# A change to a kernel

A Trainium2 kernel in raw Bass. Each change is traced through the code before it is run; then its result is given, and at the end why.

## The inputs

From the reference program:

~~~python
kernel_name = 'mk_perceiver_d1_seqx_r4_f0b60f'
~~~

The reference program's inputs, by name, type and shape:

~~~text
x: float32 [64, 32, 256]
ctx_768: float32 [64, 257, 192]
L0_xattn_Wq: float32 [256, 256]
L0_xattn_bq: float32 [256]
L0_xattn_Wk: float32 [192, 256]
L0_xattn_bk: float32 [256]
L0_xattn_Wv: float32 [192, 256]
L0_xattn_bv: float32 [256]
L0_xattn_Wo: float32 [256, 256]
L0_xattn_bo: float32 [256]
L0_attn_Wr: float32 [256, 2]
L0_attn_br: float32 [2]
L0_attn_step_bias: float32 [3]
L0_attn_ln1_g: float32 [256]
L0_attn_ln1_b: float32 [256]
L0_attn_ln2_g: float32 [256]
L0_attn_ln2_b: float32 [256]
L0_attn_ls1: float32 [256]
L0_attn_ls2: float32 [256]
L0_attn_Wqkv: float32 [256, 768]
L0_attn_Wout: float32 [256, 256]
L0_attn_Wgate: float32 [256, 256]
L0_attn_Win_ssm: float32 [256, 512]
L0_attn_conv_w: float32 [256, 1, 4]
L0_attn_conv_b: float32 [256]
L0_attn_Wout_ssm: float32 [256, 256]
L0_attn_Wg: float32 [256, 8]
L0_attn_W1: float32 [8, 256, 512]
L0_attn_W2: float32 [8, 512, 256]
L0_attn_W3: float32 [8, 256, 512]
L0_ffn_Wr: float32 [256, 8]
L0_ffn_br: float32 [8]
L0_ffn_W1: float32 [8, 256, 1024]
L0_ffn_b1: float32 [8, 1024]
L0_ffn_W2: float32 [8, 1024, 256]
L0_ffn_b2: float32 [8, 256]
~~~

## The kernel

This version passes the check below. Parts that the changes do not touch are left out, as marked.

~~~python
from contextlib import ExitStack
import numpy as np
import concourse.bass as bass
from concourse import mybir
F32 = mybir.dt.float32
I32 = mybir.dt.int32
U32 = mybir.dt.uint32
F32R = mybir.dt.float32r
ALU = mybir.AluOpType
ACT = mybir.ActivationFunctionType
AXX = mybir.AxisListType.X
P = 128
B, L, D = 64, 32, 256
S, DC = 257, 192
H, HD = 16, 16
N = B * L
T = N // P
SE = S + 1
G = 4
CLAMP = 10000.0
SCALE = HD ** -0.5
EPS = 1e-5
class Mem:
    def __init__(self, nc, st, clear=False):
        self.nc, self.st, self.sems = nc, st, []
# ... lines 26 to 30 left out
    def sb(self, name, shape, dt=F32):
        return self.st.enter_context(self.nc.sbuf_tensor(name, shape, dt))
    def ps(self, name, shape, dt=F32):
        return self.st.enter_context(self.nc.psum_tensor(name, shape, dt))
    def sem(self, name):
        self.sems.append(self.nc.alloc_semaphore(name))
        return self.sems[-1]
# ... lines 38 to 40 left out
        self.loaded = mem.sem(pre + "loaded")
# ... lines 42 to 45 left out
        self.total = 16 * len(self.loads)
    def load(self, sp):
        for dst, src in self.loads:
# ... lines 49 to 67 left out
    for _ in range(n):
# ... lines 69 to 84 left out
    src = qs[:, :, bass.ds(b * L, L)].unsqueeze(2).to_broadcast([P, 2, 2, L])
# ... lines 86 to 94 left out
        ident = p.sb("qa_ident", [P, P])
        wq = p.sb("qa_wq", [P, 2, D])
        bq = p.sb("qa_bq", [P, 2])
        stats = p.sb("qa_stats", [P, T, 6])
        mv = p.sb("qa_mv", [P, T, 2])
        ve = p.sb("qa_ve", [P, T])
        rt = p.sb("qa_rt", [P, T])
        rs = p.sb("qa_rs", [P, T])
        tmp = p.sb("qa_tmp", [P, T])
        xn = p.sb("qa_xn", [P, 2, 4, D])
        xnT = p.sb("qa_xnT", [P, 2, 2, 4 * P])
        tp = p.ps("qa_tp", [P, 2, 2, 4 * P])
# ... lines 107 to 109 left out
        step = p.sem("qa_step")
        stats_ready = p.sem("qa_stats_ready")
        mv_ready = p.sem("qa_mv_ready")
        var_ready = p.sem("qa_var_ready")
        sqrt_ready = p.sem("qa_sqrt_ready")
        xn_ready = p.sem("qa_xn_ready")
        tp_ready = p.sem("qa_tp_ready")
# ... lines 117 to 119 left out
        block = st.enter_context(nc.Block(no_gpsimd_drain=True))
# ... lines 121 to 161 left out
            def variances(h):
                for t in range(HT * h, HT * h + HT):
                    dve.wait_ge(stats_ready, t + 1)
                    dve.bn_aggr(mv[:, t, :], stats[:, t, :]).then_inc(mv_ready, 1)
                dve.wait_ge(mv_ready, HT * h + HT)
                dve.tensor_scalar(ve[:, HT * h:HT * h + HT], mv[:, HT * h:HT * h + HT, 1], EPS, None, ALU.add).then_inc(var_ready, 1)
            def scales(h):
                g = slice(HT * h, HT * h + HT)
                dve.wait_ge(sqrt_ready, h + 1)
                rsqrt_refined(dve, rt[:, g], rs[:, g], tmp[:, g], step, 5 * h, ve[:, g])
# ... lines 172 to 178 left out
            def store_turned(c):
                if c >= 2:
                    dve.wait_ge(qp_ready, 2 * c - 2)
                for k in range(2):
                    dve.wait_ge(tp_ready, 2 * c + k + 1)
                    dve.tensor_copy(xnT[:, c % 2, k, :], tp[:, c % 2, k, :]).then_inc(xnT_ready, 1)
# ... lines 185 to 202 left out
            def root(h):
                g = slice(T // 2 * h, T // 2 * h + T // 2)
                act.wait_ge(var_ready, h + 1)
                act.activation(rt[:, g], ve[:, g], ACT.Sqrt).then_inc(sqrt_ready, 1)
# ... lines 207 to 232 left out
            def turn(c):
                if c >= 2:
                    pe.wait_ge(xnT_ready, 2 * c - 2)
                pe.wait_ge(xn_ready, 4 * c + 4)
                for k in range(2):
                    for j in range(4):
                        mm = pe.transpose(tp[:, c % 2, k, P * j:P * j + P], xn[:, c % 2, j, P * k:P * k + P], ident[:])
                    mm.then_inc(tp_ready, 1)
# ... lines 241 to 297 left out
        ident = w["c_ident"]
# ... lines 299 to 301 left out
        vb = p.sb("xa_vb", [P, 4, G * HD])
# ... lines 303 to 307 left out
        total = p.sb("xa_total", [P, 2, G])
# ... lines 309 to 332 left out
        v_ready = p.sem("xa_v_ready")
        q_ready = o["q_ready"]
        s_ready = p.sem("xa_s_ready")
# ... lines 336 to 350 left out
        oT_stored = p.sem("xa_oT_stored")
# ... lines 352 to 356 left out
        block = st.enter_context(nc.Block(no_gpsimd_drain=True))
# ... lines 358 to 419 left out
            def turn(b, par, h):
                pe.wait_ge(exp_ready, b * 4 + (2 * h + 2))
                pe.wait_ge(pT_ready, b * 2 + h)
                for g in (2 * h, 2 * h + 1):
                    for t in range(2):
                        c = (2 * (g % 2) + t) * P
                        mm = pe.transpose(ptp[:, c:c + P], pr[:, par, g, P * t:P * t + P], ident[:])
                mm.then_inc(ptp_ready, 1)
# ... lines 428 to 691 left out
class Link:
    def __init__(self, eng, sem, base=0):
        self.eng, self.sem, self.base, self.n = eng, sem, base, 0
    def __call__(self, ins):
        self.n += 1
        ins.then_inc(self.sem, 1)
        self.eng.wait_ge(self.sem, self.base + self.n)
def refine(dve, link, ve, rt, rs, tmp):
    link(dve.reciprocal(rs, rt))
    link(dve.tensor_tensor(tmp, rs, rs, ALU.mult))
    link(dve.scalar_tensor_tensor(out=tmp, in0=tmp, scalar=-0.5, in1=ve, op0=ALU.mult, op1=ALU.mult))
    link(dve.scalar_tensor_tensor(out=rs, in0=tmp, scalar=1.5, in1=rs, op0=ALU.add, op1=ALU.mult))
# ... lines 704 to 714 left out
        wo, g1, b1, ident = w["Wo"], w["g1"], w["b1"], rc["ident"]
        first = p.sb("mg_first", [P, 1])
        stats = p.sb("mg_stats", [P, T, 6])
        mv = p.sb("mg_mv", [P, T, 2])
        ve = p.sb("mg_ve", [P, 2, T])
        rt = p.sb("mg_rt", [P, 2, T])
        rs = p.sb("mg_rs", [P, 2, T])
        tmp = p.sb("mg_tmp", [P, 2, T])
        shift = p.sb("mg_shift", [P, 2, T])
        xh = idle.rearrange("p a (b d) -> p (a b) d", d=D)
        xo = banks[:].rearrange("p s (t d) -> p s t d", t=2)
        tp = p.ps("mg_tp", [P, 2, 2, GT * P])
        xd_ready = p.sem("mg_xd_ready")
        xa_ready = p.sem("mg_xa_ready")
# ... lines 729 to 731 left out
        var_ready = p.sem("mg_var_ready")
        sqrt_ready = p.sem("mg_sqrt_ready")
        shift_ready = p.sem("mg_shift_ready")
        hd_ready = p.sem("mg_hd_ready")
        ha_ready = p.sem("mg_ha_ready")
        tp_ready = p.sem("mg_tp_ready")
        nT_stored = p.sem("mg_nT_stored")
        step = p.sem("mg_step")
        block = st.enter_context(nc.Block(no_gpsimd_drain=True))
# ... lines 741 to 749 left out
        def _(sp):
            for i in range(NG):
                sp.wait_ge(x1_ready, 2 * i + 2)
                sp.dma_start(base[:, GT * i:GT * i + GT, :], xs[:, GT * i:GT * i + GT, :]).then_inc(base_written[i], 16)
                if i == 0:
                    load_early(sp)
        @block.gpsimd
        def _(pool):
            for i in range(NG):
                pool.wait_ge(base_written[i], 16)
                if i == 0:
                    pool.wait_ge(xa_ready, XA)
                pool.wait_ge(xd_ready, GT * i + GT - XA)
                pool.dma_start(base[:, GT * i:GT * i + GT, :], xin[:, GT * i:GT * i + GT, :], accum_op=ALU.add
                               ).then_inc(base_added, 16)
# ... lines 765 to 839 left out
            def root(h):
                g = slice(HT * h, HT * h + HT)
                act.wait_ge(var_ready, 2 * h + 2)
                act.activation(rt[:, :, g], ve[:, :, g], ACT.Sqrt).then_inc(sqrt_ready, 1)
# ... lines 844 to 846 left out
            def store_turned(i):
                for k in range(2):
                    act.wait_ge(tp_ready, 2 * i + k + 1)
                    act.activation(nT[:, k, GT * P * i:GT * P * i + GT * P], tp[:, i % 2, k, :], ACT.Identity,
                                   bias=b1[:, k:k + 1], scale=g1[:, k:k + 1]).then_inc(nT_stored, 1)
# ... lines 852 to 895 left out
        xb = p.ps("ss_xb", [P, 2, V2])
        gb = p.ps("ss_gb", [P, 2, 512])
# ... lines 898 to 920 left out
        block = st.enter_context(nc.Block(no_gpsimd_drain=True))
# ... lines 922 to 925 left out
        def _(sp):
            load_early(sp)
# ... lines 928 to 1049 left out
def add_share(pool, base, share, i):
    g = slice(GT * i, GT * i + GT)
    return pool.dma_start(base[0:N, :].rearrange("(p t) d -> p t d", p=P)[:, g, :], share[:, g, :], accum_op=ALU.add)
def self_attention_weights(io, m, rc, mw):
    w = Early(m, "aw_")
    w.add("c_mask4", [P, 4], (whole, io["c_mask4"]))
    w.tensors.update(c_ident=rc["ident"], ls1=mw["ls1"])
    for name, n in (("Wqk2", 2 * D), ("Wv2", D)):
        w.add(name, [P, 2, n], (whole, by_rows(io[name])))
    w.add("Wout2", [P, 2, D], *[(quadrant(i), io["Wout2"].rearrange("(i k p) m -> i p k m", i=4, k=2)[i]) for i in range(4)])
# ... lines 1060 to 1066 stand in the diff
        ident, mask4 = w["c_ident"], w["c_mask4"]
        wqk, wv, wout = w["Wqk2"], w["Wv2"], w["Wout2"]
        qkT = p.sb("sa_qkT", [P, 2, 4, P])
        kbd = idle[:, 0:T // 2, :].rearrange("p (s b) (h c) -> p s b h c", s=2, h=2)
# ... lines 1071 to 1077 left out
        qkb = p.ps("sa_qkb", [P, 4, P])
        vb = p.ps("sa_vb", [P, 512])
        sb_ = p.ps("sa_sb", [P, 2, 512])
# ... lines 1081 to 1086 stand in the diff
        S_ = {n: p.sem("sa_" + n) for n in names.split()}
        (qk_ready, v_ready, s_ready, pt_ready, pv_ready, out_ready, qk_stored, k_ready,
         va_placed, vd_placed, mx_ready, es_ready, exp_ready, sm_ready, ri_ready, p_ready, pT_stored, oT_stored,
         a1_ready, xb_ready, stats_ready, vbd_zeroed, sg_ready) = S_.values()
        block = st.enter_context(nc.Block(no_gpsimd_drain=True))
        def tiles(eng, step):
            for t in range(-1, T + 2):
                step(t, t % 2)
        def there(t, back):
            return not isinstance(t, int) or 0 <= t - back < T
        def placed(j, par):
# ... lines 1098 to 1106 stand in the diff
                        pe.wait_ge(qk_stored, t + 1)
                    for c in range(4):
                        for k in range(2):
                            mm = pe.matmul(qkb[:, c, :], wqk[:, k, P * c:P * c + P],
# ... lines 1111 to 1114 left out
                if there(t, 1):
                    pe.wait_ge(es_ready, t)
                    pe.wait_ge(p_ready, t)
                    if there(t, 2):
                        pe.wait_ge(pT_stored, t - 1)
# ... lines 1120 to 1122 left out
                if there(t, 0):
                    for h in range(2):
                        for b in range(4):
                            for r in range(2):
                                rows = slice(64 * r, 64 * r + 64)
# ... lines 1128 to 1133 stand in the diff
                        pe.wait_ge(vd_placed, t + 1)
                    for k in range(2):
                        for b in range(4):
                            for j in range(4):
                                mm = pe.matmul(vb[L * j:L * j + L, 64 * b:64 * b + 64], nT[:, k, P * (t + 1) + L * b:P * (t + 1) + L * b + L],
                                               wv[:, k, :].rearrange("p (g j d) -> p g j d", g=G, j=4)[:, :, j, :],
                                               start=(k == 0 and b == 0), stop=(k == 1 and b == 3),
                                               skip_group_check=True)
                    mm.then_inc(v_ready, 1)
                if there(t, 2):
                    pe.wait_ge(oT_stored, t - 1)
# ... lines 1145 to 1149 left out
                if there(t, 1):
                    pe.wait_ge(pT_stored, t)
                    pe.wait_ge(va_placed, t * 3)
                    pe.wait_ge(vd_placed, t)
                    if there(t, 2):
                        pe.wait_ge(oT_stored, t - 1)
                    for b in range(4):
                        for g in range(G):
                            for j in range(2):
                                rows = slice(64 * j, 64 * j + 64)
                                mm = pe.matmul(otb[L * g:L * g + L, j, L * b:L * b + L],
# ... lines 1161 to 1172 stand in the diff
                    if there(t, 1):
                        pool.wait_ge(s_ready, t)
                    for b in range(4):
                        src = qkT[:, 1 - par, 2:4, L * b:L * b + L].unsqueeze(2).to_broadcast([P, 2, 4, L])
                        msk = mask4[:].unsqueeze(1).unsqueeze(3).to_broadcast([P, 2, 4, L])
                        pool.tensor_tensor(kbd[:, 1 - par, b].rearrange("p h (e k) -> p h e k", k=L),
                                           src, msk, ALU.mult).then_inc(k_ready, 1)
# ... lines 1180 to 1183 left out
                if there(t, 2):
                    c = t - 2
                    pool.wait_ge(a1_ready, c + 1)
# ... lines 1187 to 1197 stand in the diff
                act.wait_ge(xb_ready, c + 1)
                act.activation(sg[:, bass.ds(c, 1), :].rearrange("p t c -> p (t c)"),
                               xb[:, bass.ds(c, 1), :].rearrange("p t c -> p (t c)"), ACT.Copy,
                               scale=ws[:, bass.ds(c, 1)]).then_inc(sg_ready, 1)
            def store_queries_and_keys(c, par):
                act.wait_ge(qk_ready, c + 1)
# ... lines 1204 to 1209 stand in the diff
                    if there(t, 2):
                        act.wait_ge(pv_ready, t - 1)
                    for j in range(3):
                        dst, src = placed(j, par)
                        act.activation(dst, src, ACT.Copy).then_inc(va_placed, 1)
                if there(t, -1):
                    store_queries_and_keys(t + 1, 1 - par)
                if there(t, 1):
                    act.wait_ge(pt_ready, t)
# ... lines 1219 to 1239 stand in the diff
                    dve.wait_ge(s_ready, t + 1)
                    scores = sb_[:, :, 0:256].rearrange("p r (h k) -> p r h k", k=L)
# ... lines 1242 to 1245 left out
                    dve.tensor_tensor(es[:].rearrange("p (r h) k -> p r h k", r=2), scores,
                                      mx[:].rearrange("p (r h) -> p r h", r=2).unsqueeze(3).to_broadcast([P, 2, H // 2, L]),
                                      ALU.subtract).then_inc(es_ready, 1)
# ... lines 1249 to 1261 left out
                if there(t, 1):
# ... lines 1263 to 1265 left out
                    dve.tensor_copy(oT[:], otb[:, :, 0:P]).then_inc(oT_stored, 1)
                if there(t, -1):
                    dve.wait_ge(v_ready, t + 2)
                    dst, src = placed(3, 1 - par)
# ... lines 1270 to 1277 stand in the diff
CAP = 2 * N // E
J1 = 39
# ... lines 1280 to 1284 left out
         ("tiles", J1), ("low", P), ("p1", 1), ("p2", 1), ("copies", 2 * T))
def routing_constants(io, m):
# ... lines 1287 to 1296 left out
    w.add("F_b1", [P, E, F2 // P], (whole, io["F_b1"]))
    w.add("Wg", [P, 2, E], (whole, by_rows(io["Wg"])))
# ... lines 1299 to 1310 stand in the diff
    dve.wait_ge(link.sem, link.n)
    link(dve.tensor_copy(ixf[:], ix[:, :, 0:2]))
    for c in range(2):
        link(dve.tensor_tensor(sel[:, c], iota.unsqueeze(1).to_broadcast([P, T, E]),
                               ixf[:, :, c].unsqueeze(2).to_broadcast([P, T, E]), ALU.is_equal))
    dve.tensor_tensor(sel[:, 2], sel[:, 0], sel[:, 1], ALU.add).then_inc(sel_ready, 1)
def both_groups(lq, h):
    return lq[:, h, 0:2 * P].rearrange("p (i t e) -> p i t e", i=2, e=32)[:, :, :, 0:E]
NG, GT = 4, T // 4
NH, HT = 2, T // 2
def centre(dve, link, w, raw, sums, w_ready):
    for k in range(2):
        dve.scalar_tensor_tensor(out=w[:, k, 0:E], in0=sums[:, 0:E], scalar=-1.0 / D, in1=raw[:, k, 0:E],
                                 op0=ALU.mult, op1=ALU.add).then_inc(w_ready, 1)
def scaled_logits(dve, link, lg, lq, rs, bias, h):
    out = lg[:, HT * h:HT * h + HT, :].rearrange("p (i t) e -> p i t e", i=2)
    scale = rs[:, HT * h:HT * h + HT].rearrange("p (i t) -> p i t", i=2)
    link(dve.tensor_tensor(out, both_groups(lq, h), scale.unsqueeze(3).to_broadcast([P, 2, GT, E]), ALU.mult))
    link(dve.tensor_tensor(out, out, bias.unsqueeze(1).unsqueeze(1).to_broadcast([P, 2, GT, E]), ALU.add))
def normalise_rows(act, xh, x, shift, rs, tiles, ready):
    for t in tiles:
        act.activation(xh[:, t, 0:D], x[:, t, :], ACT.Identity, bias=shift[:, t:t + 1], scale=rs[:, t:t + 1]).then_inc(ready, 1)
# ... lines 1333 to 1476 stand in the diff
    with ExitStack() as st:
        p = Mem(nc, st)
        def sb(name, shape, dt=F32):
            return p.sb(pre + name, shape, dt)
        prefix, ones, reset, start, limit = [rc[n] for n in ("prefix", "ones", "reset", "first", "limit")]
        steps, tiles, lows, p1, copies = [rc[n] for n in ("steps", "tiles", "low", "p1", "copies")]
# ... lines 1483 to 1493 left out
        copy_f, idle = sb("copy_f", [P, J]), sb("idle", [P, J])
        pb = p.ps(pre + "pb", [P, 2, 512])
        inv = p.ps(pre + "inv", [P, 2, J])
        step = p.sem(pre + "step")
# ... lines 1498 to 1506 left out
        block = st.enter_context(nc.Block(no_gpsimd_drain=True))
        @block.sync
        def _(sp):
            load(sp)
        @block.gpsimd
        def _(pool):
            pool.wait_ge(source_ready, 1)
            gather(pool)
# ... lines 1515 to 1660 left out
        ident, gb, ls2 = rc["ident"], rc["gb"], rc["ls2"]
        xT = p.sb("e1_xT", [P, 2, P])
# ... lines 1663 to 1675 left out
        share = p.sb("e1_share", [P, J1])
# ... lines 1677 to 1682 left out
        xT_ready = p.sem("e1_xT_ready")
# ... lines 1684 to 1690 left out
        s_ready = p.sem("e1_s_ready")
# ... lines 1692 to 1697 left out
        block = st.enter_context(nc.Block(no_gpsimd_drain=True))
        def tiles(eng, step, lag=0):
# ... lines 1700 to 1706 left out
        def _(sp):
            sp.wait_ge(share_ready, 1)
            sp.dma_start(shares.rearrange("(p m) a -> p (m a)", p=P), weight[:].rearrange("p t c -> p (t c)")
                         ).then_inc(shares_written, 16)
# ... lines 1711 to 1879 left out
def second_router_phase(nc, io, rc, eps, base, x2, xh, xb, rs, shift, xh_ready, top, sel, sel_ready):
    with ExitStack() as st:
        p = Mem(nc, st)
        ident, iota, ones, raw, br = rc["ident"], rc["iota"], rc["ones"], rc["F_Wr"], rc["F_br"]
        w = p.sb("cr_w", [P, 2, 32])
        xT = xb[:, 0, :].rearrange("p (s k n) -> p s k n", s=2, k=2)
        stats = p.sb("cr_stats", [P, T, 6])
        mv = p.sb("cr_mv", [P, T, 2])
        ve = p.sb("cr_ve", [P, T])
        rt = p.sb("cr_rt", [P, T])
        tmp = p.sb("cr_tmp", [P, T])
        spare = p.sb("cr_spare", [P, 1])
        lgT = p.sb("cr_lgT", [P, NG, P])
        lg = p.sb("cr_lg", [P, T, E])
        ix = p.sb("cr_ix", [P, T, 8], U32)
        ixf = p.sb("cr_ixf", [P, T, 2])
        tp = p.ps("cr_tp", [P, 2, 2, GT * P])
        lp = p.ps("cr_lp", [P, 2, 512])
        lq = p.ps("cr_lq", [P, 2, 512])
        w_zeroed = p.sem("cr_w_zeroed")
        sums_ready = p.sem("cr_sums_ready")
        w_ready = p.sem("cr_w_ready")
        x2_loaded = [p.sem(f"cr_x2_loaded{i}") for i in range(NG)]
        step = p.sem("cr_step")
        var_ready = p.sem("cr_var_ready")
        sqrt_ready = p.sem("cr_sqrt_ready")
        shift_ready = p.sem("cr_shift_ready")
        tp_ready = p.sem("cr_tp_ready")
        xT_ready = p.sem("cr_xT_ready")
        lp_ready = p.sem("cr_lp_ready")
        lgT_ready = p.sem("cr_lgT_ready")
        lq_ready = p.sem("cr_lq_ready")
        block = st.enter_context(nc.Block(no_gpsimd_drain=True))
        @block.sync
        def _(sp):
            for i in range(NG):
                sp.dma_start(x2[:, GT * i:GT * i + GT, :],
                             base[0:N, :].rearrange("(p t) d -> p t d", p=P)[:, GT * i:GT * i + GT, :]).then_inc(x2_loaded[i], 16)
        @block.gpsimd
        def _(pool):
            pool.memset(w[:], 0.0).then_inc(w_zeroed, 1)
        @block.scalar
        def _(act):
            def root(h):
                act.wait_ge(var_ready, h + 1)
                act.activation(rt[:, HT * h:HT * h + HT], mv[:, HT * h:HT * h + HT, 1], ACT.Sqrt,
                               bias=eps[:, 0:1]).then_inc(sqrt_ready, 1)
            def normalise(i):
                normalise_rows(act, xh, x2, shift, rs, range(GT * i, GT * i + GT), xh_ready)
            def store_turned(i):
                if i >= 2:
                    act.wait_ge(lp_ready, i - 1)
                for k in range(2):
                    act.wait_ge(tp_ready, 2 * i + k + 1)
                    act.activation(xT[:, i % 2, k, :], tp[:, i % 2, k, :], ACT.Copy).then_inc(xT_ready, 1)
            def store_logits(i):
                act.wait_ge(lp_ready, i + 1)
                act.activation(lgT[:, i, :], lp[:, i % 2, 0:P], ACT.Copy).then_inc(lgT_ready, 1)
# ... lines 1938 to 1971 left out
            def turn_logits(i):
                pe.wait_ge(lgT_ready, i + 1)
                pe.transpose(lq[:, i // 2, P * (i % 2):P * (i % 2) + P], lgT[:, i, :], ident[:]).then_inc(lq_ready, 1)
# ... lines 1975 to 1993 left out
        def _(dve):
# ... lines 1995 to 2001 left out
            def variances(h):
                dve.wait_ge(step, link.n)
                for t in range(HT * h, HT * h + HT):
                    dve.bn_aggr(mv[:, t, :], stats[:, t, :]).then_inc(step, 1)
                    link.n += 1
                dve.wait_ge(step, link.n)
                dve.sem_inc(var_ready, 1)
                link(dve.tensor_scalar(ve[:, HT * h:HT * h + HT], mv[:, HT * h:HT * h + HT, 1], EPS, None, ALU.add))
            def scales(h):
                g = slice(HT * h, HT * h + HT)
                dve.wait_ge(sqrt_ready, h + 1)
                refine(dve, link, ve[:, g], rt[:, g], rs[:, g], tmp[:, g])
                dve.scalar_tensor_tensor(out=shift[:, g], in0=mv[:, g, 0], scalar=-1.0, in1=rs[:, g],
                                         op0=ALU.mult, op1=ALU.mult).then_inc(shift_ready, 1)
# ... lines 2016 to 2022 stand in the diff
            measure(0)
            measure(1)
            variances(0)
# ... lines 2026 to 2055 left out
def second_experts_phase(nc, io, rc, rows, x2, source, target, first, b):
    ST = CAP // P
# ... lines 2058 to 2063 left out
    ident, b1 = rc["ident"], rc["F_b1"]
# ... lines 2065 to 2072 left out
        ws = p.sb("e2_ws", [P, 2, ST])
# ... lines 2074 to 2095 left out
        block = st.enter_context(nc.Block(no_gpsimd_drain=True))
# ... lines 2097 to 2307 left out
def build_program(nc, io):
    with ExitStack() as st:
        m = Mem(nc, st)
        rows1 = nc.dram_tensor("rows1", (N, D), F32, kind="Internal").ap()
# ... lines 2312 to 2314 left out
        base = nc.dram_tensor("base", (N + P, D), F32, kind="Internal").ap()
# ... lines 2316 to 2318 left out
        base_added = m.sem("base_added")
        weight1 = m.sb("weight1", [P, T, 2])
        ws = m.sb("ws", [P, T])
        lg1 = m.sb("lg1", [P, T, E])
        eps = m.sb("eps", [P, 1])
        te = m.sb("te", [1, J1], I32)
        r_all = m.sb("r_all", [P, T, 2])
        alpha = m.sb("alpha", [P, T])
        stats = m.sb("stats", [P, T, 6])
# ... lines 2328 to 2331 left out
        xs = xs_oT[:, 0:T * D].rearrange("p (t d) -> p t d", d=D)
        oT = xs_oT[:, T * D:2 * T * D].rearrange("p (k n) -> p k n", k=2)
        xh2 = xs_oT[:, T * D:].rearrange("p (t d) -> p t d", d=D + 2)
        rc = routing_constants(io, m)
# ... lines 2336 to 2338 left out
        with ExitStack() as s0, ExitStack() as shared:
# ... lines 2340 to 2360 left out
            xb = nT_xb[:, 1, :].rearrange("p (t d) -> p t d", d=D)
# ... lines 2362 to 2364 left out
            def load_experts(sp):
                for e in range(E):
                    for c, name in enumerate(("W1", "W3")):
                        sp.dma_start(w13[:, 4 * e + 2 * c:4 * e + 2 * c + 2, :],
                                     io[name][e].rearrange("(k p) f -> p k f", p=P)).then_inc(w_loaded, 16)
# ... lines 2370 to 2375 stand in the diff
                ao = self_attention_opening(m2)
                with ExitStack() as s3:
                    sw = state_space_weights(io, Mem(nc, s3), mw)
                    retired = merge_phase(nc, mw, rc, oT, bad, mean, banks, xs, xb, nT, w13[:, 0:T // 2, :], base[0:N, :].rearrange("(p t) d -> p t d", p=P),
                                          base_written, base_added, sw.load)
# ... lines 2381 to 2387 stand in the diff
            def first_high_parts(act):
                for e in range(EARLY):
                    if e:
                        if e < NG:
                            act.wait_ge(rows1_written[e], 16)
# ... lines 2393 to 2415 stand in the diff
            second_router_phase(nc, io, rc, eps, base, xs, xh2, nT, rs2, shift2, xh2_ready, top, sel, sel_ready[1])
        source2, target2 = m.sb("source2", [P, J2], I32), m.sb("target2", [P, J2], I32)
        first2 = m.sb("first2", [P, 2, J2])
        e2 = second_experts_buffers(m)
        def write_second_rows(sp):
            load_second_experts(sp, io, e2["w"], e2["w_loaded"], 0, 0)
            sp.wait_ge(weight2_ready, 1)
            for i in range(NG):
                sp.wait_ge(xh2_ready, GT * i + GT)
                sp.dma_start(rows2.rearrange("(p t) d -> p t d", p=P)[:, GT * i:GT * i + GT, :],
                             xh2[:, GT * i:GT * i + GT, :]).then_inc(rows2_written, 16)
# ... lines 2427 to 2470 left out
~~~

## The check

Each version is built for the chip and then run in the instruction-level simulator with its race detector on. The run must end, and the outputs must be finite and agree with the reference within bounds. A version can fail by a data race, a semaphore race, a deadlock, NaN or inf, wrong values, a read of memory that it has not written, or a refusal by the build. The simulator fills memory that was never written with NaN and refuses most reads of bytes that still belong to an earlier tile. The race detector takes semaphore waits and drains, with what follows from them, as order. Queue order serves between TensorE's matmuls and transposes, except in the row-tile case below; on another engine it does not order a compute instruction's write after an earlier compute instruction's read, whatever the distance. It also counts as data races, when nothing orders them, two engines on one PSUM bank and 32-partition quadrant, reads included; two matmuls from different row tiles of one tiling mode into one bank and quadrant; and two Pool instructions in which different Q7 cores both read or both write the same 16 partitions, the cores being counted from each operand's start partition. A wait on an engine's compute instruction covers its earlier compute instructions. Most reads of SBUF or PSUM bytes last written under another tensor's name are refused, padding included.

## Change 1, to the kernel above

~~~diff
--- before.py
+++ after.py
@@ -1060,7 +1060,8 @@
     return w
 def quadrant(i):
     return lambda t: t[L * i:L * i + L]
-def self_attention_phase(nc, w, nT, sg, alpha, xb, stats, idle, ws, base, base_added, retired):
+def self_attention_phase(nc, w, nT, sg, alpha, xb, stats, idle, ws, base, base_added, retired, rc, eps, rows, lg, rs, shift,
+                         rows_ready, rows_written, top, sel, sel_ready):
     with ExitStack() as st:
         p = Mem(nc, st, clear=True)
         p.sems += retired
@@ -1081,6 +1082,41 @@
         pb = p.ps("sa_pb", [P, G, P])
         otb = p.ps("sa_otb", [P, 2, 512])
         outb = p.ps("sa_outb", [P, 512])
+        wb = p.sb("n_wb", [P, 2, 2 * E])
+        wc = p.sb("n_wc", [P, 2, 32])
+        bias = p.sb("n_bias", [P, E])
+        mv = p.sb("n_mv", [P, T, 2])
+        ve = p.sb("n_ve", [P, T])
+        rt = p.sb("n_rt", [P, T])
+        tmp = p.sb("n_tmp", [P, T])
+        spare = p.sb("n_spare", [P, 1])
+        lgT = p.sb("n_lgT", [P, NG, P])
+        ix = p.sb("n_ix", [P, T, 8], U32)
+        ixf = p.sb("n_ixf", [P, T, 2])
+        xT = [[nT[:, k, GT * P * i:GT * P * i + GT * P] for k in range(2)] for i in range(NG)]
+        bank_a, bank_b = qkb[:].rearrange("p c n -> p (c n)"), vb[:]
+        bank_c, bank_d = sb_[:, 0, :], sb_[:, 1, :]
+        tp = ((bank_a, bank_b), (bank_c, bank_d), (bank_b, bank_c), (bank_a, bank_b))
+        lp = (bank_a, bank_d, bank_c, bank_d)
+        lq = pb[:].rearrange("p g n -> p (g n)")
+        lq_last = otb[:, 0, 0:P]
+        sums = outb[:, D:D + 2 * E]
+        LATE = T - GT
+        wb_ready = p.sem("n_wb_ready")
+        w_zeroed = p.sem("n_w_zeroed")
+        sums_ready = p.sem("n_sums_ready")
+        w_ready = p.sem("n_w_ready")
+        aggr_ready = p.sem("n_aggr_ready")
+        var_ready = p.sem("n_var_ready")
+        sqrt_ready = p.sem("n_sqrt_ready")
+        shift_ready = p.sem("n_shift_ready")
+        step_ready = p.sem("n_step_ready")
+        tp_ready = p.sem("n_tp_ready")
+        xTa_ready = p.sem("n_xTa_ready")
+        xTd_ready = p.sem("n_xTd_ready")
+        lp_ready = p.sem("n_lp_ready")
+        lgT_ready = p.sem("n_lgT_ready")
+        lq_ready = p.sem("n_lq_ready")
         names = ("qk_ready v_ready s_ready pt_ready pv_ready out_ready qk_stored k_ready "
                  "va_placed vd_placed mx_ready es_ready exp_ready sm_ready ri_ready p_ready pT_stored oT_stored "
                  "a1_ready xb_ready stats_ready vbd_zeroed sg_ready")
@@ -1098,9 +1134,67 @@
             rows = slice(L * j, L * j + L)
             dst = vbd[rows, par, :, :, HD * j:HD * j + HD].rearrange("k b g d -> k (b g) d")
             return dst, vb[rows, 0:D].rearrange("k (n d) -> k n d", d=HD)
+        @block.sync
+        def _(sp):
+            sp.wait_ge(rows_ready, GT)
+            write_rows(sp, rows, idle, 0, rows_written[0])
         @block.tensor
         def _(pe):
             pe.wait_ge(w.loaded, w.total)
+            pe.wait_ge(rc.loaded, rc.total)
+            def turn(i, k, js):
+                for j in js:
+                    mm = pe.transpose(tp[i][k][:, P * j:P * j + P], xb[:, GT * i + j, P * k:P * k + P], ident[:])
+                mm.then_inc(tp_ready, 1)
+            def logits(i, js):
+                for k in range(2):
+                    for j in js:
+                        mm = pe.matmul(lp[i][32 * j:32 * j + 32, 0:P], wc[:, k, :], xT[i][k][:, P * j:P * j + P],
+                                       start=(k == 0), stop=(k == 1), skip_group_check=True)
+                if js[-1] == GT - 1:
+                    mm.then_inc(lp_ready, 1)
+            def turn_logits(i, out):
+                pe.wait_ge(lgT_ready, i + 1)
+                pe.transpose(out, lgT[:, i, :], ident[:]).then_inc(lq_ready, 1)
+            def sum_weights():
+                pe.wait_ge(wb_ready, 2)
+                for k in range(2):
+                    mm = pe.matmul(sums, rc["ones"], wb[:, k, :], start=(k == 0), stop=(k == 1))
+                mm.then_inc(sums_ready, 1)
+            def first_groups_turned():
+                pe.wait_ge(w_ready, 3)
+                pe.wait_ge(xTa_ready, 2)
+                logits(0, range(GT))
+                pe.wait_ge(es_ready, T)
+                pe.wait_ge(xb_ready, 2 * GT)
+                turn(1, 0, range(GT))
+                turn(1, 1, range(GT))
+            def third_group_turned():
+                pe.wait_ge(xb_ready, 3 * GT)
+                turn(2, 0, range(GT))
+                pe.wait_ge(xTd_ready, 1)
+                turn(2, 1, range(GT))
+            def last_group():
+                pe.wait_ge(xTd_ready, 2)
+                logits(1, range(GT))
+                pe.wait_ge(xTa_ready, 4)
+                logits(2, range(GT))
+                pe.wait_ge(lgT_ready, 1)
+                pe.wait_ge(xb_ready, T - 1)
+                for k in range(2):
+                    turn(3, k, range(GT - 1))
+                pe.wait_ge(pT_stored, T)
+                for i in range(NG - 1):
+                    turn_logits(i, lq[:, P * i:P * i + P])
+                pe.wait_ge(xTa_ready, 6)
+                pe.wait_ge(xb_ready, T)
+                for k in range(2):
+                    turn(3, k, range(GT - 1, GT))
+                logits(3, range(GT - 1))
+                pe.wait_ge(xTa_ready, 8)
+                logits(3, range(GT - 1, GT))
+                pe.wait_ge(oT_stored, T)
+                turn_logits(3, lq_last)
             def step(t, par):
                 if there(t, -1):
                     if there(t, 0):
@@ -1128,6 +1222,12 @@
                                 mm = pe.matmul(sb_[L * b:L * b + L, r, P * h:P * h + P], qkT[rows, par, h, L * b:L * b + L],
                                                kbd[rows, par, b, h, :], start=True, stop=True, skip_group_check=True)
                     mm.then_inc(s_ready, 1)
+                if t == 0:
+                    sum_weights()
+                if t == T - 1:
+                    pe.wait_ge(va_placed, T * 3)
+                    pe.wait_ge(vd_placed, T)
+                    turn(0, 1, range(GT))
                 if there(t, -1):
                     if there(t, 0):
                         pe.wait_ge(va_placed, t * 3 + 3)
@@ -1161,12 +1261,26 @@
                                                vbd[rows, 1 - par, b, g, L * j:L * j + L], pT[rows, 2 * (g % 2) + g // 2, L * b:L * b + L],
                                                start=True, stop=True, skip_group_check=True)
                     mm.then_inc(pv_ready, 1)
+                if t == T - 2:
+                    pe.wait_ge(qk_stored, T)
+                    pe.wait_ge(xb_ready, GT)
+                    turn(0, 0, range(GT))
+                if t == T - 1:
+                    first_groups_turned()
+                if t == T:
+                    third_group_turned()
             tiles(pe, step)
+            last_group()
         @block.gpsimd
         def _(pool):
             pool.wait_ge(w.loaded, w.total)
             for a in range(2):
                 pool.memset(vbd[:, a], 0.0).then_inc(vbd_zeroed, 1)
+            pool.wait_ge(rc.loaded, rc.total)
+            for n in range(2):
+                pool.tensor_tensor(wb[:, :, E * n:E * n + E], rc["Wg"][:], rc["gb"][:, n, :].unsqueeze(2).to_broadcast([P, 2, E]),
+                                   ALU.mult).then_inc(wb_ready, 1)
+            pool.memset(wc[:], 0.0).then_inc(w_zeroed, 1)
             def step(t, par):
                 if there(t, -1):
                     pool.wait_ge(qk_stored, t + 2)
@@ -1187,11 +1301,14 @@
                     att = sg[:, bass.ds(c, 1), :].rearrange("p t c -> p (t c)")
                     x = xb[:, bass.ds(c, 1), :].rearrange("p t c -> p (t c)")
                     pool.tensor_tensor(x, att, x, ALU.add).then_inc(xb_ready, 1)
-                if isinstance(t, int) and t == T - 1:
-                    pool.wait_ge(sg_ready, T - GT)
-                    for i in range(NG - 1):
-                        add_share(pool, base, sg, i).then_inc(base_added, 16)
+                if t in (2 * GT, 3 * GT, T - 1):
+                    i = min(t // GT - 2, 1) if t < T - 1 else 2
+                    pool.wait_ge(sg_ready, GT * i + GT)
+                    add_share(pool, base, sg, i).then_inc(base_added, 16)
             tiles(pool, step)
+            pool.wait_ge(sg_ready, T)
+            add_share(pool, base, sg, NG - 1).then_inc(base_added, 16)
+            pool.wait_ge(base_added, 32 * NG)
         @block.scalar
         def _(act):
             def share(c):
@@ -1204,6 +1321,17 @@
                 if there(c, 2):
                     act.wait_ge(s_ready, c - 1)
                 act.activation(qkT[:, par], qkb[:], ACT.Copy).then_inc(qk_stored, 1)
+            def root(h):
+                g = slice(0, LATE) if h == 0 else slice(LATE, T)
+                act.wait_ge(var_ready, h + 1)
+                act.activation(rt[:, g], mv[:, g, 1], ACT.Sqrt, bias=eps[:, 0:1]).then_inc(sqrt_ready, 1)
+            def store_turned(i, k, n, js):
+                act.wait_ge(tp_ready, n)
+                c = slice(P * js[0], P * js[-1] + P)
+                act.activation(xT[i][k][:, c], tp[i][k][:, c], ACT.Copy).then_inc(xTa_ready, 1)
+            def store_logits(i):
+                act.wait_ge(lp_ready, i + 1)
+                act.activation(lgT[:, i, :], lp[i][:, 0:P], ACT.Copy).then_inc(lgT_ready, 1)
             def step(t, par):
                 if there(t, 0):
                     act.wait_ge(v_ready, t + 1)
@@ -1219,21 +1347,78 @@
                     if there(t, 2):
                         act.wait_ge(pv_ready, t - 1)
                     act.activation(pT[:], pb[:], ACT.Copy).then_inc(pT_stored, 1)
+                if t == T - 1:
+                    store_turned(0, 1, 2, range(GT))
                 if there(t, 0):
                     act.wait_ge(es_ready, t + 1)
                     act.activation(es[:], es[:], ACT.Exp, scale=SCALE).then_inc(exp_ready, 1)
+                if t == T - 1:
+                    act.activation(spare[:], eps[:], ACT.Sqrt)
                 if there(t, 3):
                     share(t - 3)
+                if t == T - 2:
+                    act.wait_ge(v_ready, T)
+                    store_turned(0, 0, 1, range(GT))
+                if t == T - 1:
+                    store_logits(0)
+                if t == T:
+                    root(0)
+                    store_turned(2, 0, 5, range(GT))
+                    store_turned(2, 1, 6, range(GT))
             act.wait_ge(vbd_zeroed, 2)
             tiles(act, step)
+            store_logits(1)
+            store_logits(2)
+            for k in range(2):
+                store_turned(3, k, 7 + k, range(GT - 1))
+            for k in range(2):
+                store_turned(3, k, 9 + k, range(GT - 1, GT))
+            root(1)
+            store_logits(3)
             share(T - 1)
+            act.wait_ge(shift_ready, 1)
+            act.wait_ge(s_ready, T)
+            normalise_rows(act, idle, xb, shift, rs, range(2 * GT), rows_ready)
         @block.vector
         def _(dve):
             dve.wait_ge(w.loaded, w.total)
+            link = Link(dve, step_ready)
+            def aggregate(c):
+                dve.wait_ge(stats_ready, c + 1)
+                dve.bn_aggr(mv[:, c, :], stats[:, c, :]).then_inc(aggr_ready, 1)
             def measure(c):
                 dve.wait_ge(xb_ready, c + 1)
                 dve.bn_stats(stats[:, bass.ds(c, 1), :].rearrange("p t c -> p (t c)"),
                              xb[:, bass.ds(c, 1), :].rearrange("p t c -> p (t c)")).then_inc(stats_ready, 1)
+                if c >= 1:
+                    aggregate(c - 1)
+            def variances(h):
+                g = slice(0, LATE) if h == 0 else slice(LATE, T)
+                dve.wait_ge(aggr_ready, g.stop)
+                dve.tensor_scalar(ve[:, g], mv[:, g, 1], EPS, None, ALU.add).then_inc(var_ready, 1)
+            def scales(h):
+                g = slice(0, LATE) if h == 0 else slice(LATE, T)
+                dve.wait_ge(var_ready, h + 1)
+                dve.wait_ge(sqrt_ready, h + 1)
+                refine(dve, link, ve[:, g], rt[:, g], rs[:, g], tmp[:, g])
+                dve.scalar_tensor_tensor(out=shift[:, g], in0=mv[:, g, 0], scalar=-1.0, in1=rs[:, g],
+                                         op0=ALU.mult, op1=ALU.mult).then_inc(shift_ready, 1)
+            def centre_weights():
+                dve.wait_ge(w_zeroed, 1)
+                dve.wait_ge(sums_ready, 1)
+                centre(dve, link, wc, wb, sums, w_ready)
+                dve.tensor_copy(bias[:], sums[:, E:2 * E]).then_inc(w_ready, 1)
+            def store_turned(i, k, n):
+                dve.wait_ge(tp_ready, n)
+                dve.tensor_copy(xT[i][k], tp[i][k]).then_inc(xTd_ready, 1)
+            def pick(bank, first, n):
+                g = slice(GT * first, GT * first + GT * n)
+                out = lg[:, g, :].rearrange("p (i t) e -> p i t e", i=n)
+                scale = rs[:, g].rearrange("p (i t) -> p i t", i=n)
+                src = bank.rearrange("p (i t e) -> p i t e", i=n, e=32)[:, :, :, 0:E]
+                link(dve.tensor_tensor(out, src, scale.unsqueeze(3).to_broadcast([P, n, GT, E]), ALU.mult))
+                link(dve.tensor_tensor(out, out, bias[:].unsqueeze(1).unsqueeze(1).to_broadcast([P, n, GT, E]), ALU.add))
+                find_two(dve, link, lg, top, ix, range(g.start, g.stop))
             dve.wait_ge(vbd_zeroed, 2)
             def step(t, par):
                 if there(t, 0):
@@ -1270,8 +1455,24 @@
                     dve.tensor_copy(dst, src).then_inc(vd_placed, 1)
                 if there(t, 3):
                     measure(t - 3)
+                if t == 0:
+                    centre_weights()
+                if t == T - 1:
+                    store_turned(1, 0, 3)
+                    store_turned(1, 1, 4)
+                    variances(0)
             tiles(dve, step)
+            dve.wait_ge(w_ready, 3)
+            scales(0)
             measure(T - 1)
+            aggregate(T - 1)
+            variances(1)
+            dve.wait_ge(lq_ready, NG - 1)
+            pick(lq[:, 0:P * (NG - 1)], 0, NG - 1)
+            scales(1)
+            dve.wait_ge(lq_ready, NG)
+            pick(lq_last, NG - 1, 1)
+            mark_two(dve, link, ix, ixf, rc["iota"], sel, sel_ready)
 E = 8
 F1 = 512
 F2 = 1024
@@ -1299,12 +1500,12 @@
     w.add("F_Wr", [P, 2, E], (whole, by_rows(io["F_Wr"])))
     w.add("F_br", [P, E], (whole, io["F_br"].partition_broadcast(P)))
     return w
-def find_two(dve, link, lg, top, ix, h):
-    for t in range(HT * h, HT * h + HT):
+def find_two(dve, link, lg, top, ix, tiles):
+    for t in tiles:
         link.n += 1
         dve.max(top[:, t, :], lg[:, t, :]).then_inc(link.sem, 1)
     dve.wait_ge(link.sem, link.n)
-    for t in range(HT * h, HT * h + HT):
+    for t in tiles:
         link.n += 1
         dve.max_index(ix[:, t, :], top[:, t, :], lg[:, t, :]).then_inc(link.sem, 1)
 def mark_two(dve, link, ix, ixf, iota, sel, sel_ready):
@@ -1333,144 +1534,6 @@
 def write_rows(sp, rows, xh, i, written):
     sp.dma_start(rows.rearrange("(p t) d -> p t d", p=P)[:, GT * i:GT * i + GT, 0:D],
                  xh[:, GT * i:GT * i + GT, :]).then_inc(written, 16)
-def first_router_phase(nc, io, rc, eps, x, stats, rows, xh, lg, share, base, base_added, rs, shift, xd_ready, xa_ready, rows_written,
-                       top, sel, sel_ready):
-    with ExitStack() as st:
-        p = Mem(nc, st)
-        ident, gb, iota, ones, wg = rc["ident"], rc["gb"], rc["iota"], rc["ones"], rc["Wg"]
-        wb = p.sb("n_wb", [P, 2, 2 * E])
-        w = p.sb("n_w", [P, 2, 32])
-        bias = p.sb("n_bias", [P, E])
-        mv = p.sb("n_mv", [P, T, 2])
-        ve = p.sb("n_ve", [P, T])
-        rt = p.sb("n_rt", [P, T])
-        tmp = p.sb("n_tmp", [P, T])
-        xT = p.sb("n_xT", [P, NG, 2, GT * P])
-        lgT = p.sb("n_lgT", [P, NG, P])
-        ix = p.sb("n_ix", [P, T, 8], U32)
-        ixf = p.sb("n_ixf", [P, T, 2])
-        tp = p.ps("n_tp", [P, 2, 2, GT * P])
-        lp = p.ps("n_lp", [P, 2, 512])
-        lq = p.ps("n_lq", [P, 2, 512])
-        w_zeroed = p.sem("n_w_zeroed")
-        wb_ready = p.sem("n_wb_ready")
-        sums_ready = p.sem("n_sums_ready")
-        w_ready = p.sem("n_w_ready")
-        step = p.sem("n_step")
-        var_ready = p.sem("n_var_ready")
-        sqrt_ready = p.sem("n_sqrt_ready")
-        shift_ready = p.sem("n_shift_ready")
-        tp_ready = p.sem("n_tp_ready")
-        xT_ready = p.sem("n_xT_ready")
-        lp_ready = p.sem("n_lp_ready")
-        lgT_ready = p.sem("n_lgT_ready")
-        lq_ready = p.sem("n_lq_ready")
-        block = st.enter_context(nc.Block(no_gpsimd_drain=True))
-        @block.sync
-        def _(sp):
-            sp.wait_ge(xd_ready, GT)
-            write_rows(sp, rows, xh, 0, rows_written[0])
-            sp.wait_ge(xa_ready, GT)
-            write_rows(sp, rows, xh, 1, rows_written[1])
-        @block.gpsimd
-        def _(pool):
-            pool.wait_ge(rc.loaded, rc.total)
-            for n in range(2):
-                pool.tensor_tensor(wb[:, :, E * n:E * n + E], wg[:], gb[:, n, :].unsqueeze(2).to_broadcast([P, 2, E]),
-                                   ALU.mult).then_inc(wb_ready, 1)
-            pool.memset(w[:], 0.0).then_inc(w_zeroed, 1)
-            add_share(pool, base, share, NG - 1).then_inc(base_added, 16)
-            pool.wait_ge(base_added, 32 * NG)
-        @block.scalar
-        def _(act):
-            act.wait_ge(var_ready, 1)
-            act.activation(rt[:], mv[:, :, 1], ACT.Sqrt, bias=eps[:, 0:1]).then_inc(sqrt_ready, 1)
-            def store_turned(i, k):
-                act.wait_ge(tp_ready, 2 * i + k + 1)
-                act.activation(xT[:, i, k, :], tp[:, i % 2, k, :], ACT.Copy).then_inc(xT_ready, 1)
-            def store_logits(i):
-                act.wait_ge(lp_ready, i + 1)
-                act.activation(lgT[:, i, :], lp[:, i % 2, 0:P], ACT.Copy).then_inc(lgT_ready, 1)
-            for i in range(2):
-                store_turned(i, 0)
-                store_turned(i, 1)
-            store_logits(0)
-            store_turned(2, 0)
-            store_turned(2, 1)
-            store_logits(1)
-            store_turned(3, 0)
-            store_turned(3, 1)
-            store_logits(2)
-            store_logits(3)
-            act.wait_ge(shift_ready, 1)
-            normalise_rows(act, xh, x, shift, rs, range(GT, 2 * GT), xa_ready)
-        @block.tensor
-        def _(pe):
-            def turn(i):
-                if i >= 2:
-                    pe.wait_ge(xT_ready, 2 * i - 2)
-                for k in range(2):
-                    for j in range(GT):
-                        mm = pe.transpose(tp[:, i % 2, k, P * j:P * j + P], x[:, GT * i + j, P * k:P * k + P], ident[:])
-                    mm.then_inc(tp_ready, 1)
-            def logits(i):
-                pe.wait_ge(xT_ready, 2 * i + 2)
-                if i >= 2:
-                    pe.wait_ge(lgT_ready, i - 1)
-                for k in range(2):
-                    for j in range(GT):
-                        mm = pe.matmul(lp[32 * j:32 * j + 32, i % 2, 0:P], w[:, k, :], xT[:, i, k, P * j:P * j + P],
-                                       start=(k == 0), stop=(k == 1), skip_group_check=True)
-                mm.then_inc(lp_ready, 1)
-            def turn_logits(i):
-                pe.wait_ge(lgT_ready, i + 1)
-                pe.transpose(lq[:, i // 2, P * (i % 2):P * (i % 2) + P], lgT[:, i, :], ident[:]).then_inc(lq_ready, 1)
-            pe.wait_ge(rc.loaded, rc.total)
-            turn(0)
-            pe.wait_ge(wb_ready, 2)
-            for k in range(2):
-                mm = pe.matmul(lq[:, 1, 0:2 * E], ones, wb[:, k, :], start=(k == 0), stop=(k == 1))
-            mm.then_inc(sums_ready, 1)
-            turn(1)
-            pe.wait_ge(w_zeroed, 1)
-            pe.wait_ge(w_ready, 3)
-            logits(0)
-            turn(2)
-            logits(1)
-            turn_logits(0)
-            turn_logits(1)
-            turn(3)
-            logits(2)
-            turn_logits(2)
-            logits(3)
-            turn_logits(3)
-        @block.vector
-        def _(dve):
-            link = Link(dve, step)
-            dve.wait_ge(rc.loaded, rc.total)
-            for t in range(T):
-                link.n += 1
-                dve.bn_aggr(mv[:, t, :], stats[:, t, :]).then_inc(step, 1)
-            dve.wait_ge(step, link.n)
-            dve.sem_inc(var_ready, 1)
-            link(dve.tensor_scalar(ve[:], mv[:, :, 1], EPS, None, ALU.add))
-            dve.wait_ge(w_zeroed, 1)
-            dve.wait_ge(sums_ready, 1)
-            centre(dve, link, w, wb, lq[:, 1, :], w_ready)
-            dve.tensor_copy(bias[:], lq[:, 1, E:2 * E]).then_inc(w_ready, 1)
-            dve.wait_ge(sqrt_ready, 1)
-            refine(dve, link, ve[:], rt[:], rs[:], tmp[:])
-            dve.scalar_tensor_tensor(out=shift[:], in0=mv[:, :, 0], scalar=-1.0, in1=rs[:],
-                                     op0=ALU.mult, op1=ALU.mult).then_inc(shift_ready, 1)
-            for t in range(GT):
-                dve.tensor_scalar(xh[:, t, :], x[:, t, :], mv[:, t, 0:1], rs[:, t:t + 1],
-                                  ALU.subtract, ALU.mult).then_inc(xd_ready, 1)
-            dve.wait_ge(w_ready, 3)
-            for h in range(2):
-                dve.wait_ge(lq_ready, 2 * h + 2)
-                scaled_logits(dve, link, lg, lq, rs, bias[:], h)
-                find_two(dve, link, lg, top, ix, h)
-            mark_two(dve, link, ix, ixf, iota, sel, sel_ready)
 def route_phase(nc, pre, rc, top, sel, sel_ready, weight, te, source, target, place_of, lg, capped, load, opening, early_work, scalar_work, gather,
                 weight_ready=None, first=None):
     J, M2 = J2 if capped else J1, 2 * T
@@ -2016,7 +2079,7 @@
             def pick(h):
                 dve.wait_ge(lq_ready, 2 * h + 2)
                 scaled_logits(dve, link, lg, lq, rs, br[:], h)
-                find_two(dve, link, lg, top, ix, h)
+                find_two(dve, link, lg, top, ix, range(HT * h, HT * h + HT))
             dve.wait_ge(w_zeroed, 1)
             dve.wait_ge(sums_ready, 1)
             centre(dve, link, w, raw, lq[:, 1, :], w_ready)
@@ -2370,6 +2433,9 @@
                     sp.dma_start(w2[:, 4 * e:4 * e + 4, :],
                                  io["W2"][e].rearrange("(k p) d -> p k d", p=P)).then_inc(w_loaded, 16)
             sg = oT[:].rearrange("p k (t c) -> p (k t) c", c=D)
+            rs1, shift1 = m0.sb("rs1", [P, T]), m0.sb("shift1", [P, T])
+            xa_ready = m0.sem("n_xa_ready")
+            rows1_written = [m0.sem(f"rows1_written{i}") for i in range(NG)]
             with ExitStack() as s2:
                 m2 = Mem(nc, s2)
                 aw = self_attention_weights(io, m2, rc, mw)
@@ -2381,7 +2447,8 @@
                     shared.close()
                     retired += state_space_phase(nc, sw, nT, xb, sg, r_all, base_added, lambda sp: (aw.load(sp), load_experts(sp)),
                                                  rc, aw, ao, alpha, ws)
-                self_attention_phase(nc, aw, nT, sg, alpha, xb, stats, xs, ws, base, base_added, retired)
+                self_attention_phase(nc, aw, nT, sg, alpha, xb, stats, xs, ws, base, base_added, retired, rc, eps, rows1, lg1, rs1, shift1,
+                                     xa_ready, rows1_written, top, sel, sel_ready[0])
             source1, target1 = m0.sb("source1", [P, J1], I32), m0.sb("target1", [P, J1], I32)
             place1 = m0.sb("place1", [P, J1], I32)
             e1 = first_experts_buffers(m0, w13, w2, (at_xs_oT, at_nT_xb, at_w13))
@@ -2393,23 +2460,18 @@
                         high_w1_of(act, e1, e)
                     high_w3_of(act, e1, e)
                 act.activation(alpha[:, 0:1], r_all[:, 0, 1:2], ACT.Silu)
-            rs1, shift1 = m0.sb("rs1", [P, T]), m0.sb("shift1", [P, T])
-            xd_ready, xa_ready = m0.sem("n_xd_ready"), m0.sem("n_xa_ready")
-            rows1_written = [m0.sem(f"rows1_written{i}") for i in range(NG)]
             xh1 = xs
             def last_rows(act):
                 normalise_rows(act, xh1, xb, shift1, rs1, range(2 * GT, T), xa_ready)
             def write_last_rows(sp):
-                for i in (2, 3):
-                    sp.wait_ge(xa_ready, GT * i)
+                for i in range(1, NG):
+                    sp.wait_ge(xa_ready, GT * i + GT)
                     write_rows(sp, rows1, xh1, i, rows1_written[i])
             def first_rows(pool):
                 for i in range(NG):
                     pool.wait_ge(rows1_written[i], 16)
                 for j in range(2):
                     gather_rows(pool, e1["x"][:, j, :], rows1, source1[:, j:j + 1]).then_inc(e1["x_loaded"][j], 16)
-            first_router_phase(nc, io, rc, eps, xb, stats, rows1, xh1, lg1, sg, base, base_added, rs1, shift1, xd_ready, xa_ready,
-                               rows1_written, top, sel, sel_ready[0])
             route_phase(nc, "r1_", rc, top, sel, sel_ready[0], weight1, te, source1, target1, place1, lg1, False, write_last_rows, last_rows,
                         lambda act: [act.wait_ge(w_loaded, 16 * 3 * E), act.wait_ge(rows1_written[0], 16), high_w1_of(act, e1, 0)], first_high_parts, first_rows)
             first_experts_phase(nc, rc, rows1, base, shares, source1, target1, place1, te, e1, weight1, lg1, ws)
~~~

### Trace

1. Hunks, in order.
 - The signature gains rc, eps, rows, lg, rs, shift and others.
 - New SBUF tiles (`n_wb` to `n_ixf`), about 3.4 KB per partition. `xT` is laid over `nT`. The router's PSUM views lie over the phase's own banks: a=`qkb`, b=`vb`, c and d=`sb_`, `lq`=`pb`, `lq_last`=`otb` bank 0, `sums`=`outb[:, 256:272]`. Fifteen semaphores are added.
 - A sync block is added, PE, ACT and DVE get router work inside the tile loop, and Pool gets its router work ahead of that loop.
 - `add_share` is issued at t=8, 12, 15 and at the end.
 - `find_two` takes a range. `first_router_phase` is removed.
 - `rs1`, `shift1`, `xa_ready` and `rows1_written` move up. `write_last_rows` covers groups 1 to 3.

2. Constants: T=16, GT=4, NG=4, LATE=12, t from -1 to 17. `tp_ready` runs as follows: t=14 `turn(0,0)`=1; t=15 `turn(0,1)`=2, then group 1 gives 3 and 4; t=16 group 2 gives 5 and 6; the tail gives 7, 8, 9, 10. The consumers ask for 1, 2 (ACT), 3, 4 (DVE), 5, 6, 7, 8, 9, 10 (ACT). `xTa_ready` ends at 8 and `xTd_ready` at 2. `lp_ready` is raised only if `js[-1] == GT - 1`, so `logits(3, range(3))` adds none and the total is 4. The counts agree.

3. Does `xT` overwrite `nT` while QK or V matmuls still read it? Those for tile 15 issue at PE step 14. ACT runs `act.wait_ge(v_ready, T)` before its first store. DVE has waited `v_ready` 16 in its step 14 before storing group 1. Both follow the last reads.

4. Bank a: `turn(0,0)` waits `qk_stored` 16, so ACT's read of `qkb` is over. `logits(0)` rewrites bank a after `xTa_ready` 2. `turn(3,0)` follows `lgT_ready` 1. The split fourth tile is written after `xTa_ready` 6, so ACT is no longer reading the first three. No overlap on a.

5. Bank b: `turn(0,1)` waits `va_placed` 48 and `vd_placed` 16, covering both engines' V reads. `turn(2,0)` comes after `xTa_ready` 2, and `turn(3,1)` after `xTa_ready` 4. Bank c: `turn(1,0)` waits `es_ready` 16, after DVE's last score read; `turn(2,1)` waits `xTd_ready` 1; `logits(2)` waits `xTa_ready` 4. Bank d: `turn(1,1)` is also behind `es_ready` 16, `logits(1)` waits `xTd_ready` 2, and `logits(3)` comes behind `turn_logits(1)`, which waited `lgT_ready` 2. Each reuse has a wait.

6. `pb`: three transposed logits go in after `pT_stored` 16, and DVE reads after `lq_ready` 3, while PE moves to a, b, d and `otb`. `otb` bank 0 is written after `oT_stored` 16. `sums` in `outb`: could the first output matmul collide with DVE's read? That matmul is at t=2 behind `oT_stored` 1, which DVE raises in step 1, after `centre_weights` in step 0. The wait covers the earlier reads.

7. Accumulation bits: `logits` writes quadrant j with start at k=0. The Trainium skill's PSUM page makes the zero region bank by written quadrant, so different j do not clear each other, and tile 3 in a later call is its own quadrant. All are K=128, so there are no differing row tiles; the 64-row score matmuls in c and d are separated by `es_ready`. The 24 unused rows per quadrant come from `wc` zeros and are written.

8. Deadlock in step 15. PE needs `p_ready` 15 (Pool step 14), k for tile 15 (Pool step 14), and `va_placed` 48 (ACT step 15, which needs `v_ready` 16 and `pv_ready` 14 from PE step 14). ACT then needs `pt_ready` 15, already issued by PE ahead of `turn(0,1)`, and next `tp_ready` 2. PE's pv needs `pT_stored` 15, which ACT raises before waiting on 2. `first_groups_turned` waits `es_ready` 16; DVE gets `s_ready` 16 beforehand. DVE's `pv_ready` 15 precedes PE's waits in `first_groups_turned`. DVE `measure(12)` needs `xb_ready` 13 from Pool step 14. `tp_ready` 3 and 4 need PE past its waits for `w_ready` 3, `xTa_ready` 2, `es_ready` 16 and `xb_ready` 8, none of which needs DVE's later work. No circle.

9. Step 16 and the tail. DVE reached `variances(0)` in step 15: `measure(12)` has aggregated tile 11, giving `aggr_ready` 12, equal to `g.stop`. ACT `root(0)` gets `var_ready` 1. `turn(2,1)` needs `xTd_ready` 1, from DVE step 15. PE's tail needs `xb_ready` 15 and 16, from Pool steps 16 and 17. The output matmul of tile 15 is in PE step 17, before `last_group`, so `xb_ready` 16 does not depend on it. `root(1)` needs `measure(15)`, `aggregate(15)` and `variances(1)`, none of which wait for ACT's later work. The lines producing `a1_ready` are left out.

10. DVE hazards: does `scales` read `mv` or `ve` too early? It waits `var_ready` itself, and `variances` waited `aggr_ready`. `refine` links each step, and `pick` reads `rs` after that. `bias` is covered by `dve.wait_ge(w_ready, 3)`. `max`, `max_index` and `mark_two` wait on `link.n`. The removed `dve.wait_ge(rc.loaded, ...)` matters for `iota`: PE waits rc.loaded before `sums_ready`, which DVE awaits. `w_zeroed`, dropped from PE, reaches it through `w_ready`.

11. Does `normalise_rows` into `idle` tiles 0 to 7 hit `kbd`? `kbd` is exactly those eight tiles (2·4·2·128 = 2048 = 8·256). `act.wait_ge(s_ready, T)` follows the last score read, and Pool's writes precede those reads. `shift_ready` 1 covers `rs` and `shift` 0 to 11, and only 0 to 7 are used. DVE's second `refine` touches 12 to 15.

12. Pool shares: i = 0, 1, 2 at t = 8, 12, 15 with `sg_ready` 4, 8, 12. ACT raises these in steps 6, 10 and 14, the last before its `v_ready` wait. The groups are disjoint in `sg` and `base`. The final wait 32·4=128 equals 4+4 DMAs of 16. The DMA page warns about accumulates meeting on the same bytes; the merge phase's adds must be complete before t=8. The old code also had no printed wait here, and the state-space phase, which receives `base_added`, is left out.

13. Hand-over: `xa_ready` is 8 after this phase and 16 after `last_rows`. SP waits 4 here, then 8, 12, 16. Tiles 8 to 15 are normalised after the block ends, when both `scales` have been issued ahead of linked DVE work. Local `rows = slice(...)` lives inside nested functions and does not shadow the DRAM argument for SP.

14. Legality: `pick` views 384 columns as 3·4·32 and 128 as 1·4·32. `tensor_tensor` takes one PSUM input, and Pool touches only SBUF. PSUM gets no new tensor. The SBUF and semaphore totals cannot be formed, but the growth is small.

15. Forecast: no printed line opens a race, a cycle or an unwritten read. The riskiest new access is ACT's store over `nT` at t=14, closed by `act.wait_ge(v_ready, T)`; next come the bank c/d reuses, closed by `es_ready` T, `xTd_ready`, `xTa_ready` and `lgT_ready`. What remains is the unseen base_added wait and resource totals. A pass is expected.

Verdict before the run: it passes the check (chance of passing: 81 in 100).

### Result

The version passed the check. It also gave the right result on a Trainium2 chip.

## Why change 1 passed

A near version failed with a data race:

~~~text
PsumBankConflict: PSUM bank conflict (core 0): Activation READ(sa_qkb) and the earlier PE WRITE(sa_qkb) both use PSUM bank 0, partitions 0-31, and nothing orders them: the earlier instruction is PE instruction #6180 and engine Activation is only synchronized with PE instructions through #6173.
Prior Instruction I-12327 :  PE Matmult wait:S[sa_xb_ready]>=16 out=[dt.float32@sa_qkb_set+384:[[512, 128], [1, 128]]] in=[dt.float32@rc_ident_set:[[128, 128], [1, 128]], dt.float32@nT_xb_set+7936:[[8192, 128], [1, 128]]] start_tensor_calc=True stop_tensor_calc=True is_transpose=True tile_size=(128, 128) tile_position=(0, 0)  update:S[n_tp_ready]++1
[cut]
~~~

From that version to this one:

~~~diff
--- before.py
+++ after.py
@@ -1187,8 +1187,8 @@
                 for i in range(NG - 1):
                     turn_logits(i, lq[:, P * i:P * i + P])
+                pe.wait_ge(xTa_ready, 6)
                 pe.wait_ge(xb_ready, T)
                 for k in range(2):
                     turn(3, k, range(GT - 1, GT))
-                pe.wait_ge(xTa_ready, 6)
                 logits(3, range(GT - 1))
                 pe.wait_ge(xTa_ready, 8)
~~~

The easiest place to break is bank a (`qkb`) in `last_group`. `turn(3, k, range(GT - 1))` fills columns 0 to 383 and raises `tp_ready` to 7 and 8. ACT then copies them out with `store_turned(3, k, 7 + k, range(GT - 1))`, raising `xTa_ready` to 5 and 6. The fourth tile goes into columns 384 to 511 of the same banks. Disjoint columns do not help: the rule, from the stated check and the Trainium skill's PSUM page, is per bank and 32-partition quadrant, reads included. Here `pe.wait_ge(xTa_ready, 6)` precedes that write.

The near version had this wait after `turn(3, k, range(GT - 1, GT))`. Its message shows PE #6180 writing `sa_qkb_set+384`, reading `nT_xb_set+7936` (tile 15, k=0) and waiting only on `sa_xb_ready` >= 16. That wait says nothing of ACT's copy. The ACT instruction is not printed; it is likely `store_turned(3, 0, 7, ...)`. Being synchronized only through #6173 fits the end of `turn(3, 0, range(3))`, with k=1's three transposes and three `turn_logits` between. Bank b (`vb`) had the same gap for k=1, by the code; no run reported it. The router's remaining reuses of banks a to d are each behind `qk_stored`, `va_placed` with `vd_placed`, `es_ready`, `xTd_ready`, `xTa_ready` or `lgT_ready`; those of `pb` and `otb` are behind `pT_stored` and `oT_stored`.

The trace in hindsight. The forecast was right. Step 4 decided it: it names the split fourth tile in bank a and the `xTa_ready` 6 wait, exactly the line the near version had too late. Step 5 clears `turn(3,1)` on bank b with `xTa_ready` 4, which covers its first three tiles; the same wait for 6 covers the fourth. Step 12 left the merge adds and the state-space phase's `base_added` wait to left-out lines, and steps 9 and 14 left `a1_ready` and the space and semaphore totals open. The pass and the correct chip result settle these for this version.

To carry over. When a group of PSUM transposes is split so that its last tile is written later into the same bank, check that the writer waits for the other engine's copy of the earlier tiles before that write, even though the columns are disjoint.
